# A change to a kernel

A Trainium2 kernel in raw Bass. Each change is traced through the code before it is run; then its result is given, and at the end why.

## The inputs

From the reference program:

~~~python
kernel_name = 'mk_decoder_postln_d1_seqx_r8_cc8c5e'
~~~

The reference program's inputs, by name, type and shape:

~~~text
x: float32 [32, 64, 256]
ctx_2048: float32 [32, 64, 256]
L0_attn_w_project: float32 [768, 256]
L0_attn_w_out: float32 [256, 256]
L0_xattn_Wq: float32 [64, 64]
L0_xattn_bq: float32 [64]
L0_xattn_Wk: float32 [64, 64]
L0_xattn_bk: float32 [64]
L0_xattn_Wv: float32 [64, 64]
L0_xattn_bv: float32 [64]
L0_xattn_Wo: float32 [64, 64]
L0_xattn_bo: float32 [64]
L0_ffn_w1: float32 [1024, 256]
L0_ffn_b1: float32 [1024]
L0_ffn_ln_g: float32 [1024]
L0_ffn_ln_b: float32 [1024]
L0_ffn_w2: float32 [256, 1024]
L0_ffn_b2: float32 [256]
~~~

## The kernel

This version passes the check below. Parts that the changes do not touch are left out, as marked.

~~~python
from contextlib import ExitStack
import numpy as np
import concourse.bass as bass
from concourse import mybir
ALU = mybir.AluOpType
ACT = mybir.ActivationFunctionType
AXL = mybir.AxisListType
F32 = mybir.dt.float32
BF16 = mybir.dt.bfloat16
P = 128
D = 256
NPAIR = 16
SEQ = 64
SH, SD = 16, 16
XH, XC = 8, 8
INNER = 1024
# ... lines 17 to 25 left out
class Pair:
    def __init__(self, turn, off):
        self.turn, self.off = turn, off
        self.v = 2 * turn + off
        self.p = off % 2
        self.uses = turn + off // 2
    def plus(self, n):
        return Pair(self.turn, self.off + n)
class Event:
    def __init__(self, sem, steps):
        self.sem, self.steps = sem, steps
    def at(self, pair, step):
        return self.steps * pair.v + step
def build_layer(nc, x, xT, ctx, wpT, woT, xW, xB, rows, w1T, w2T, attn_tables, rotary_tables, out):
    with ExitStack() as outer:
# ... lines 41 to 68 left out
        XALL = sb("XALL", [P, NPAIR, D])
        ones = sb("ones", [P, P])
        wsum, wmean, winv = sb("wsum", [P, 2]), sb("wmean", [P, 2]), sb("winv", [P, 2])
        amax, sumsq, rms = sb("amax", [P, NPAIR]), sb("sumsq", [P, NPAIR]), sb("rms", [P, NPAIR])
        ceil1, inv1 = sb("ceil1", [P, NPAIR]), sb("inv1", [P, NPAIR])
        mul1, deq1 = sb("mul1", [P, NPAIR]), sb("deq1", [P, NPAIR])
        halves = sb("halves", [P, NPAIR])
        rnd, nrnd = sb("rnd", [P, 1]), sb("nrnd", [P, 1])
        US = sb("US", [P, 2, D])
        RD = sb("RD", [P, 16])
        AN = sb("AN", [P, 2, 2, SEQ])
# ... lines 80 to 91 left out
        XT = sb("XT", [P, 2, 2, P])
        C = sb("C", [P, 2, D])
        QK = sb("QK", [P, 4, P])
# ... lines 95 to 101 left out
        AO = sb("AO", [P, 2, P])
# ... lines 103 to 147 left out
        def wait(eng, ev, pair, step):
            eng.wait_ge(ev.sem, ev.at(pair, step))
        def carry_wait():
            nc.vector.tensor_copy(unused[:], half[:])
        def has(pair, back):
            return not isinstance(pair.v, int) or pair.v >= back
        def tile_at(i, n):
            return i.plus(n // 16), n % 16
        def u_transpose(pe, i, b, ps):
            wait(pe, u_sb, i, b + 1)
            for u in range(2):
                for s4 in range(2):
                    q = 2 * u + s4
                    last = nc.tensor.transpose(ps[:, P * q:P * q + P], US[:, s4, P * u:P * u + P], ident)
            last.then_inc(ut_ps.sem, 1)
        def att_transpose(pe, i, ps):
            wait(pe, u_nrm, i, 4)
            for u in range(2):
                last = nc.tensor.transpose(ps[:, P * u:P * u + P], AN[:, u].rearrange("p b c -> p (b c)"), ident)
            last.then_inc(at_ps.sem, 1)
# ... lines 168 to 175 left out
        def square_sum(act, i):
# ... lines 177 to 179 left out
            nc.scalar.activation(sqs[:].unsqueeze(1), XALL[:, bass.ds(i.v, 1), :], ACT.Square,
                                 accum_out=sumsq[:, bass.ds(i.v, 1)]).then_inc(s_sq, 1)
        def u_norm(dve, i, b, g):
# ... lines 183 to 189 left out
            nc.vector.reciprocal(RD[:].rearrange("p (u h) -> p u h", u=2).unsqueeze(3),
                                 sums[:, :, :, XC:XC + 1]).then_inc(u_nrm.sem, 1)
            wait(dve, u_nrm, i, 2 * b + 1)
            nc.vector.tensor_tensor(AN[:, :, b, :].rearrange("p u (h c) -> p u h c", c=XC), sums[:, :, :, 0:XC],
                                    RD[:].rearrange("p (u h) -> p u h", u=2).unsqueeze(3).broadcast_to([P, 2, XH, XC]),
                                    ALU.mult).then_inc(u_nrm.sem, 1)
        def norm2_stats(dve, i, g):
# ... lines 197 to 200 left out
            nc.vector.scalar_tensor_tensor(out=Y2[:].unsqueeze(1), in0=g_b[g][:, 0:D].unsqueeze(1), scalar=xb["o"],
                                           in1=XALL[:, bass.ds(i.v, 1), :], op0=ALU.add, op1=ALU.add).then_inc(ln2.sem, 1)
            wait(dve, ln2, i, 1)
            nc.vector.bn_stats(st2[:], Y2[:]).then_inc(ln2.sem, 1)
            wait(dve, ln2, i, 2)
            carry_wait()
            nc.vector.bn_aggr(mv2[:], st2[:]).then_inc(ln2.sem, 1)
        def norm2(dve, i):
            wait(dve, ln2, i, 5)
            nc.vector.tensor_scalar(XALL[:, bass.ds(i.v, 1), :], Y2[:].unsqueeze(1), mv2[:, 0:1], rs2[:, 1:2],
                                    ALU.subtract, ALU.mult).then_inc(ln2.sem, 1)
            wait(dve, ln2, i, 6)
            nc.vector.tensor_reduce(amax[:, bass.ds(i.v, 1)], XALL[:, bass.ds(i.v, 1), :], AXL.X, ALU.max,
                                    apply_absolute_value=True).then_inc(s_amax, 1)
        def rstd(pool, ev, i, mv, rs):
            wait(pool, ev, i, 3)
            nc.gpsimd.tensor_tensor(rs[:, 0:1], mv[:, 1:2], epsc[:], ALU.add).then_inc(ev.sem, 1)
            wait(pool, ev, i, 4)
            nc.gpsimd.tensor_tensor(rs[:, 1:2], rs[:, 0:1], half[:], ALU.pow).then_inc(ev.sem, 1)
        def bodies(eng, body):
            body(Pair(0, 0), first=True)
            with eng.Fori(0, 6) as turn:
                body(Pair(turn, 1))
                body(Pair(turn, 2))
            body(Pair(0, 13), selfs=False)
            body(Pair(0, 14), selfs=False, rotary=False)
            body(Pair(0, 15), selfs=False, rotary=False, last=True)
        @block.sync
        def _(sp):
            def load_x(a):
                if has(a, 2):
                    wait(sp, ln1, a.plus(-2), 1)
                sp.dma_start(X[:, a.p, :], x[bass.ds(a.v, 1)].rearrange("o p d -> (o p) d")).then_inc(ld_x[a.p], 16)
            def load_xT(a):
                if has(a, 2):
                    wait(sp, vs_ps, a.plus(-2), 1)
                sp.dma_start(XT[:, a.p], xT[bass.ds(a.v, 1)].rearrange("o p k t -> (o p) k t")).then_inc(ld_xT[a.p], 16)
            def load_c(j):
# ... lines 239 to 241 left out
                sp.dma_start(C[:, j.p, :], ctx[bass.ds(j.v, 1)].rearrange("o p d -> (o p) d")).then_inc(ld_c[j.p], 16)
# ... lines 243 to 272 left out
            p0, p1, p2 = (Pair(0, a) for a in range(3))
# ... lines 274 to 293 left out
            load_xT(Pair(0, 3))
# ... lines 295 to 307 left out
            def body(i, selfs=True, rotary=True, last=False, more=True):
# ... lines 309 to 314 left out
                if not last:
# ... lines 316 to 322 left out
                if not last:
# ... lines 324 to 328 left out
            body(Pair(0, 0))
            with sp.Fori(0, 5) as turn:
                body(Pair(turn, 1))
                body(Pair(turn, 2))
            body(Pair(0, 11))
            body(Pair(0, 12), more=False)
            body(Pair(0, 13), more=False, selfs=False)
            body(Pair(0, 14), more=False, selfs=False, rotary=False)
            body(Pair(0, 15), more=False, selfs=False, rotary=False, last=True)
# ... lines 338 to 342 left out
        def _(pe):
# ... lines 344 to 349 left out
            def qk_proj(a):
                pe.wait_ge(ld_xT[a.p], 16 * (a.uses + 1))
                ps = use(head_banks(a)[0], qk_sb, a, 1)
                for c in range(4):
                    for k in range(2):
                        last = nc.tensor.matmul(ps[:, P * c:P * c + P], wp[:, k, P * c:P * c + P],
                                                XT[:, a.p, k, :], start=k == 0, stop=k == 1)
                last.then_inc(qk_ps.sem, 1)
            def v_proj(a):
                ps = use(head_banks(a)[1], vs_sb, a, 3)
                for k in range(2):
                    last = nc.tensor.matmul(ps[:, 0:D], XT[:, a.p, k, :], wp[:, k, 2 * D:3 * D], start=k == 0, stop=k == 1)
                last.then_inc(vs_ps.sem, 1)
            def scores(a, chunks=(0, 1)):
                for c in chunks:
# ... lines 365 to 368 left out
                    for b in range(2):
                        last = nc.tensor.matmul(ps[SEQ * b:SEQ * b + SEQ, :], QK[:, c, SEQ * b:SEQ * b + SEQ],
                                                KM[:, c, :, SEQ * b:SEQ * b + SEQ],
                                                start=False, stop=True, skip_group_check=True)
                    last.then_inc(sc_ps.sem, 1)
            def transpose_p(a):
                wait(pe, s_norm, a, 1)
                for g in range(2):
                    ps = use(tail_banks(a)[1 - g], pt_sb, a, g + 1)
                    for j in range(4):
                        h = 2 * (4 * g + j)
                        last = nc.tensor.transpose(ps[:, P * j:P * j + P],
                                                   SP[:, h:h + 2, :].rearrange("p h s -> p (h s)"), ident)
                    last.then_inc(pt_ps.sem, 1)
            def self_pv(a):
# ... lines 384 to 387 left out
                for j in range(8):
                    for b in range(2):
                        col = P * (j // 4) + SEQ * b
                        last = nc.tensor.matmul(ps[32 * (j % 4):32 * (j % 4) + 32, col:col + SEQ],
                                                VM[:, b, 32 * j:32 * j + 32], PT[:, j, SEQ * b:SEQ * b + SEQ],
                                                start=True, stop=True)
                last.then_inc(ao_ps.sem, 1)
            def out_proj(a):
                ps = use(tail_banks(a)[0], ln1, a, 1)
                wait(pe, ao_sb, a, 1)
                for c in range(2):
                    last = nc.tensor.matmul(ps[:, 0:D], AO[:, c, :], wout[:, c, :], start=c == 0, stop=c == 1)
                last.then_inc(op_ps.sem, 1)
# ... lines 401 to 410 left out
            def xv_proj(v):
                pe.wait_ge(ld_c[v.p], 16 * (v.uses + 1))
                ps = use(g_b[0], xv_sb, v, 1)
                for s in range(2):
                    last = nc.tensor.matmul(ps[:, P * s:P * s + P], C[:, v.p, P * s:P * s + P], xw["v"],
                                            start=True, stop=True)
                last.then_inc(xv_ps.sem, 1)
            def max_tile(i, n):
# ... lines 419 to 424 left out
                for e in range(2):
                    h = 2 * hp + e
                    last = nc.tensor.matmul(mx_b[n % 2][:, D * e:D * e + D],
                                            QA[0:K_MAX, 2 * i.p + b, h, P * u:P * u + P],
                                            KA[0:K_MAX, 2 * i.p + b, h, :], start=True, stop=True)
                last.then_inc(mx_ps.sem, 1)
# ... lines 431 to 435 left out
            def exp_tile(i, n):
                b, (s4, sc, hp) = n // 8, ((n // 4) % 2, (n // 2) % 2, n % 2)
# ... lines 438 to 441 left out
                for e in range(2):
                    h = 4 * s4 + 2 * hp + e
                    last = nc.tensor.matmul(e_b[n % 2][:, D * e:D * e + D],
                                            KA[0:K_EXP, 2 * i.p + b, h, P * sc:P * sc + P],
                                            QA[0:K_EXP, 2 * i.p + b, h, :], start=True, stop=True)
                last.then_inc(e_ps.sem, 1)
            def pv_tile(i, n):
                b, (s4, sc, hp) = n // 8, ((n // 4) % 2, (n // 2) % 2, n % 2)
                if n % 8 == 0:
                    wait(pe, xv_sb, i, 1)
                    if has(i, 1):
                        wait(pe, u_sb, i.plus(-1), b + 1)
                wait(pe, e_sb, i, n + 1)
                for e in range(2):
                    j = 2 * hp + e
                    last = nc.tensor.matmul(u_b[b][32 * j:32 * j + 32, D * s4:D * s4 + D],
                                            VA[:, i.p, sc, b, 4 * s4 + j, :], PB[:, n % 4, e, :],
                                            start=sc == 0, stop=sc == 1)
                last.then_inc(pv.sem, 1)
            def weight_total(g):
                use(g_b[g], Event(s_wq, 0), Pair(0, 0), 1)
                pe.wait_ge(s_wabs, 2)
                nc.tensor.matmul(g_b[g][:, 0:2], ones[:], wsum[:], start=True, stop=True).then_inc(s_wtot, 1)
            p0, p1, p2 = (Pair(0, a) for a in range(3))
# ... lines 466 to 476 left out
            transpose_p(p0)
            self_pv(p0)
            out_proj(p0)
            scores(p1)
            rotary_proj("q", g_b[1], p0)
            qk_proj(p2)
            v_proj(p2)
            xv_proj(p0)
            transpose_p(p1)
            self_pv(p1)
            out_proj(p1)
            scores(p2)
            rotary_proj("q", e_b[1], p1)
            wait(pe, ro_sb["k"], p1, 2)
            for n in range(8):
                max_tile(p0, n)
            max_transpose(p0, 0, 1)
            for n in range(8, AHEAD):
                max_tile(p0, n)
            wait(pe, ro_sb["q"], p1, 2)
            wait(pe, sc_sub, p2, 4)
            def body(i, first=False, selfs=True, rotary=True, last=False):
                a, j = i.plus(3), i.plus(2)
                if not first:
                    prev = i.plus(-1)
                    if has(i, 14) and isinstance(i.v, int):
                        last_read[g_b[0].name] = (u_nrm.sem, u_nrm.at(prev, 2))
                        last_read[g_b[1].name] = (mt_sb.sem, mt_sb.at(i, 1)) if i.v > 14 else (s_wq, 1)
                    else:
                        last_read[g_b[0].name] = (sc_sub.sem, sc_sub.at(j, 4))
                        last_read[g_b[1].name] = (sc_sub.sem, sc_sub.at(j, 2))
                for s in range(16):
                    nxt, n = tile_at(i, s + AHEAD)
# ... lines 510 to 515 stand in the diff
                        u_transpose(pe, prev, 1, use(g_b[1], u_nrm, prev, 4))
                    if s == 2:
                        max_transpose(i, 1, 0)
                    if s == 3 and rotary:
                        transpose_p(j)
                    if s == 4 and rotary:
                        self_pv(j)
                    if s == 5 and rotary:
                        out_proj(j)
                    if s == 5 and not first:
                        att_transpose(pe, prev, use(g_b[1], at_sb, prev, 1))
                    if s == 7 and not first:
                        x_out_proj(pe, prev, use(g_b[0], ln2, prev, 1))
                    if s == 8 and rotary:
# ... lines 530 to 536 stand in the diff
                    if s == 12:
                        u_transpose(pe, i, 0, use(g_b[0], u_nrm, i, 2))
                        if not last:
                            max_transpose(i.plus(1), 0, 1)
                    if s == 13 and selfs:
                        scores(a, (0,))
                    if s == 13 and isinstance(i.v, int) and i.v == 13:
                        weight_total(1)
                    if s == 14 and selfs:
# ... lines 546 to 553 stand in the diff
                wait(act, qk_ps, a, 1)
                if has(a, 1):
                    wait(act, sc_ps, a.plus(-1), 2)
                    wait(act, km, a.plus(-1), 2)
                nc.scalar.activation(QK[:].rearrange("p c t -> p (c t)"), head_banks(a)[0][:, :], ACT.Copy).then_inc(qk_sb.sem, 1)
            def v_copy(a):
                wait(act, vs_ps, a, 1)
                if has(a, 1):
                    act.wait_ge(crossed, 32 * a.v)
                    wait(act, ao_ps, a.plus(-1), 1)
                nc.scalar.activation(VS[:], head_banks(a)[1][:, 0:D], ACT.Copy).then_inc(vs_sb.sem, 1)
                for b in range(2):
                    rows = slice(SEQ * b, SEQ * b + SEQ)
                    nc.scalar.activation(VM[rows, b].rearrange("p (j e f) -> p j e f", e=2, f=SD)[:, :, b],
                                         head_banks(a)[1][rows, 0:D].rearrange("p (j e f) -> p j e f", e=2, f=SD)[:, :, b],
                                         ACT.Copy).then_inc(vs_sb.sem, 1)
            def self_exp(a):
                wait(act, sc_sub, a, 4)
                flat = SP[:].rearrange("p h s -> p (h s)")
                nc.scalar.activation(flat, flat, ACT.Exp, scale=SD ** -0.5).then_inc(s_exp.sem, 1)
            def pt_copy(a):
                for g in range(2):
                    wait(act, pt_ps, a, g + 1)
                    if has(a, 1):
                        wait(act, ao_ps, a.plus(-1), 1)
                    nc.scalar.activation(PT[:, 4 * g:4 * g + 4, :].rearrange("p j t -> p (j t)"),
                                         tail_banks(a)[1 - g][:, :], ACT.Copy).then_inc(pt_sb.sem, 1)
            def ao_copy(a):
                wait(act, ao_ps, a, 1)
                if has(a, 1):
                    wait(act, op_ps, a.plus(-1), 1)
                nc.scalar.activation(AO[:].rearrange("p c t -> p (c t)"), tail_banks(a)[1][:, 0:D], ACT.Copy).then_inc(ao_sb.sem, 1)
            def mt_copy(i, b, g):
                wait(act, mt_ps, i, b + 1)
# ... lines 588 to 597 left out
            def u_copy(i, b):
                wait(act, pv, i, 8 * b + 8)
                if b == 1:
                    wait(act, ut_ps, i, 1)
                elif has(i, 1):
                    wait(act, ut_ps, i.plus(-1), 2)
                nc.scalar.activation(US[:].rearrange("p s t -> p (s t)"), u_b[b][:, :], ACT.Copy).then_inc(u_sb.sem, 1)
            def x_keep(a):
                wait(act, ln1, a, 6)
                nc.scalar.activation(XALL[:, bass.ds(a.v, 1), :], X1[:].unsqueeze(1), ACT.Copy).then_inc(ln1.sem, 1)
            def weight_sum(k):
                act.wait_ge(ld_ffn, 32)
                nc.scalar.activation((w1q, w2q)[k][:].rearrange("p k n -> p (k n)"), (w1f, w2f)[k][:], ACT.Abs,
                                     accum_out=wsum[:, k:k + 1]).then_inc(s_wabs, 1)
            def weight_round(k):
                act.wait_ge(s_wq, 2)
                nc.scalar.activation((w1f, w2f)[k][:], (w1f, w2f)[k][:], ACT.Identity, bias=rnd[:],
                                     scale=winv[:, k:k + 1]).then_inc(s_wround, 1)
            p0, p1, p2 = (Pair(0, a) for a in range(3))
            act.wait_ge(s_init, NINIT)
            nc.scalar.activation(QA[:].rearrange("p a h t -> p (a h t)").bitcast(F32), zero[:].broadcast_to([P, 4 * XH * D // 2]),
                                 ACT.Copy).then_inc(s_pad, 1)
            qk_copy(p0)
            v_copy(p0)
            qk_copy(p1)
            self_exp(p0)
            pt_copy(p0)
            ao_copy(p0)
            v_copy(p1)
            x_keep(p0)
            self_exp(p1)
            qk_copy(p2)
            pt_copy(p1)
            ao_copy(p1)
            v_copy(p2)
            x_keep(p1)
            self_exp(p2)
            mt_copy(p0, 0, 1)
            def body(i, first=False, selfs=True, rotary=True, last=False):
# ... lines 637 to 642 stand in the diff
                        mt_copy(i, 1, 0)
                    if s == 3 and rotary:
                        pt_copy(j)
                    if s == 4 and rotary:
                        ao_copy(j)
                    if s == 5 and not first:
                        at_copy(act, i.plus(-1), 1)
                    if s == 7 and rotary:
                        x_keep(j)
                    if s == 8:
                        u_copy(i, 0)
                    if s == 13 and not first:
                        square_sum(act, i.plus(-1))
                    if s == 11 and selfs:
                        v_copy(a)
                    if s == 12 and not last:
                        mt_copy(i.plus(1), 0, 1)
                    if s == 15 and selfs:
                        self_exp(a)
                    if isinstance(i.v, int) and i.v == 13 and s in (7, 9):
# ... lines 663 to 670 stand in the diff
                if has(a, 1):
                    wait(eng, sc_ps, a.plus(-1), 2)
                ops.tensor_tensor(KM[:, c], QK[:, 2 + c, :].unsqueeze(1).broadcast_to([P, 8, P]),
                                  kmask.unsqueeze(2).broadcast_to([P, 8, P]), ALU.mult).then_inc(km.sem, 1)
        def self_norm(eng, ops, a):
            wait(eng, s_sum, a, 2)
            ops.tensor_tensor(SP[:], SP[:], srec[:].unsqueeze(2).broadcast_to([P, SH, SEQ]),
                              ALU.mult).then_inc(s_norm.sem, 1)
        def split_parts(eng, ops, n, j):
            ev = split[n]
            wait(eng, ro_sb[n], j, 2)
            a, b = rot[n][:, 0, :], rot[n][:, 1, :]
            ops.tensor_tensor(full[n][:], a, b, ALU.add).then_inc(ev.sem, 1)
            if has(j, 1):
                eng.wait_ge(stored[n][1 - j.p], 16 * (j.plus(-1).uses + 1))
            p0, p1, p2 = PART_SLOT[n]
            ops.tensor_tensor(part[n][:, p0, :], a, b, ALU.add).then_inc(ev.sem, 1)
            wait(eng, ev, j, 2)
            ops.tensor_tensor(part[n][:, p1, :], full[n][:], part[n][:, p0, :], ALU.subtract).then_inc(ev.sem, 1)
            wait(eng, ev, j, 3)
            ops.tensor_tensor(full[n][:], full[n][:], part[n][:, p0, :], ALU.subtract).then_inc(ev.sem, 1)
            wait(eng, ev, j, 4)
            ops.tensor_tensor(part[n][:, p2, :], full[n][:], part[n][:, p1, :], ALU.subtract).then_inc(ev.sem, 1)
        @block.vector
        def _(dve):
            def minus_max(a, chunks=(0, 1)):
                for c in chunks:
                    sc = head_banks(a)[1 - c][:, :].rearrange("p (h s) -> p h s", s=SEQ)
                    wait(dve, sc_ps, a, c + 1)
                    nc.vector.tensor_reduce(smax[:, 8 * c:8 * c + 8], sc, AXL.X, ALU.max).then_inc(sc_sub.sem, 1)
                    wait(dve, sc_sub, a, 2 * c + 1)
                    if has(a, 1):
                        wait(dve, pt_ps, a.plus(-1), 2)
                    nc.vector.tensor_tensor(SP[:, 8 * c:8 * c + 8, :], sc,
                                            smax[:, 8 * c:8 * c + 8].unsqueeze(2).broadcast_to([P, 8, SEQ]),
                                            ALU.subtract).then_inc(sc_sub.sem, 1)
            def self_sum(a):
# ... lines 708 to 710 left out
                nc.vector.tensor_reduce(ssum[:], SP[:], AXL.X, ALU.add).then_inc(s_sum.sem, 1)
                wait(dve, s_sum, a, 1)
                nc.vector.reciprocal(srec[:], ssum[:]).then_inc(s_sum.sem, 1)
            def norm1_stats(a):
                wait(dve, op_ps, a, 1)
                dve.wait_ge(ld_x[a.p], 16 * (a.uses + 1))
                nc.vector.tensor_tensor(Y1[:], tail_banks(a)[0][:, 0:D], X[:, a.p, :], ALU.add).then_inc(ln1.sem, 1)
                wait(dve, ln1, a, 1)
                nc.vector.bn_stats(st1[:], Y1[:]).then_inc(ln1.sem, 1)
                wait(dve, ln1, a, 2)
                carry_wait()
                nc.vector.bn_aggr(mv1[:], st1[:]).then_inc(ln1.sem, 1)
            def norm1(a):
# ... lines 724 to 727 left out
                nc.vector.tensor_scalar(X1[:], Y1[:], mv1[:, 0:1], rs1[:, 1:2], ALU.subtract, ALU.mult).then_inc(ln1.sem, 1)
            def rotate(n, bank, j):
# ... lines 730 to 732 left out
                for m, tab in ((0, cos), (1, sin)):
                    nc.vector.scalar_tensor_tensor(out=rot[n][:, m, :], in0=bank[:, D * m:D * m + D],
                                                   scalar=xb[n + "AB"[m]], in1=tab[:],
                                                   op0=ALU.add, op1=ALU.mult).then_inc(ro_sb[n].sem, 1)
            def xv_bias(v):
# ... lines 738 to 741 left out
                nc.vector.tensor_tensor(
                    dst, g_b[0][:, 0:D].rearrange("p (q h c) -> p q h c", q=4, h=XH),
                    bvr.rearrange("p (h c) -> p h c", h=XH).unsqueeze(1).broadcast_to([P, 4, XH, XC]),
                    ALU.add).then_inc(xv_sb.sem, 1)
# ... lines 746 to 753 left out
            def negate(i, b):
# ... lines 755 to 759 left out
                nc.vector.tensor_scalar(NM[:, 0, :], MX[:, b].rearrange("p h u -> p (h u)"), -1.0, None, ALU.mult).then_inc(negm.sem, 1)
                wait(dve, negm, i, 2 * b + 1)
                nc.vector.scalar_tensor_tensor(out=NM[:, 1, :], in0=MX[:, b].rearrange("p h u -> p (h u)"), scalar=-1.0, in1=NM[:, 0, :],
                                               op0=ALU.mult, op1=ALU.subtract).then_inc(negm.sem, 1)
# ... lines 764 to 771 left out
            def weight_scale():
                dve.wait_ge(s_wtot, 1)
                nc.vector.tensor_scalar(wmean[:], g_b[1][:, 0:2], 1.0 / (D * INNER), 1e-5, ALU.mult, ALU.max).then_inc(s_wq, 1)
# ... lines 775 to 784 left out
            nc.vector.tensor_copy(maskb[:], mask.unsqueeze(1).broadcast_to([P, 8, SEQ])).then_inc(s_tab, 1)
            p0, p1, p2 = (Pair(0, a) for a in range(3))
# ... lines 787 to 797 left out
            rotate("q", g_b[1], p0)
            split_parts(dve, nc.vector, "q", p0)
            self_sum(p1)
            self_norm(dve, nc.vector, p1)
            dve.wait_ge(s_ones, 1)
            xv_bias(p0)
            norm1_stats(p1)
            norm1(p1)
            minus_max(p2)
            rotate("q", e_b[1], p1)
            for n in range(8):
                max_tile(p0, n)
            negate(p0, 0)
            for n in range(8, AHEAD):
                max_tile(p0, n)
            def body(i, first=False, selfs=True, rotary=True, last=False):
                a, j = i.plus(3), i.plus(2)
                for s in range(16):
                    nxt, n = tile_at(i, s + AHEAD)
                    if not last or s + AHEAD < 16:
                        max_tile(nxt, n)
                        if n % 8 == 7:
                            negate(nxt, n // 8)
                    if s == 0 and rotary:
                        self_sum(j)
                    if s == 1 and not first:
                        u_norm(dve, i.plus(-1), 1, 1)
                    if s == 5 and rotary:
                        norm1_stats(j)
                    if s == 6 and rotary:
                        norm1(j)
                    if s == 7 and not first:
                        norm2_stats(dve, i.plus(-1), 0)
                    if s == 8 and rotary:
# ... lines 832 to 838 stand in the diff
                    if s == 12:
                        u_norm(dve, i, 0, 0)
                    if s == 13 and selfs:
                        minus_max(a, (0,))
                    if s == 14 and selfs:
                        minus_max(a, (1,))
                    if s == 14 and isinstance(i.v, int) and i.v == 13:
                        weight_scale()
                    if s in (5, 9) and isinstance(i.v, int) and i.v == 14:
                        weight_clip(0, s // 4 - 1)
                    if s in (3, 7) and last:
                        weight_clip(1, s // 4)
            bodies(dve, body)
        @block.gpsimd
        def _(pool):
            nc.gpsimd.memset(KA[96:128].rearrange("p a h t -> p (a h t)"), 1.0).then_inc(s_pad, 1)
            pool.wait_ge(s_pad, NPAD)
            p0, p1, p2 = (Pair(0, a) for a in range(3))
            pool.wait_ge(ld_att, 16)
            pool.wait_ge(s_init, NINIT)
            split_parts(pool, nc.gpsimd, "k", p0)
            k_mask(pool, nc.gpsimd, p1)
            rstd(pool, ln1, p0, mv1, rs1)
            split_parts(pool, nc.gpsimd, "k", p1)
            k_mask(pool, nc.gpsimd, p2)
            rstd(pool, ln1, p1, mv1, rs1)
            split_parts(pool, nc.gpsimd, "q", p1)
            def body(i, first=False, selfs=True, rotary=True, last=False):
                a, j = i.plus(3), i.plus(2)
                if rotary:
                    self_norm(pool, nc.gpsimd, j)
                if selfs:
                    k_mask(pool, nc.gpsimd, a)
# ... lines 872 to 874 left out
                if not first:
# ... lines 876 to 881 left out
        H = sb("H", [P, NPAIR, INNER])
# ... lines 883 to 887 left out
        def bodies1(eng, body):
            for t in range(5):
                body(Pair(0, t), [t - k >= 0 for k in range(4)])
            with eng.Fori(0, 5) as turn:
                body(Pair(turn, 5), [True] * 4)
                body(Pair(turn, 6), [True] * 4)
            for t in range(15, 19):
                body(Pair(0, t), [t - k < NPAIR for k in range(4)])
# ... lines 896 to 905 left out
        def _(dve):
# ... lines 907 to 909 left out
            def factors(cols, n):
                c = cols
                nc.vector.tensor_scalar(sumsq[:, c], sumsq[:, c], 1.0 / D, EPS, ALU.mult, ALU.add).then_inc(s_pow, 1)
# ... lines 913 to 915 left out
                link(nc.vector.tensor_tensor(ceil1[:, c], amax[:, c], rms[:, c], ALU.mult), 5 * n + 1)
                link(nc.vector.tensor_scalar(ceil1[:, c], ceil1[:, c], 1e-5, None, ALU.max), 5 * n + 2)
                link(nc.vector.reciprocal(inv1[:, c], ceil1[:, c]), 5 * n + 3)
                link(nc.vector.scalar_tensor_tensor(out=mul1[:, c], in0=inv1[:, c], scalar=127.0, in1=rms[:, c],
                                                    op0=ALU.mult, op1=ALU.mult), 5 * n + 4)
                link(nc.vector.tensor_scalar(deq1[:, c], ceil1[:, c], wmean[:, 0:1], 1.0 / 127.0, ALU.mult, ALU.mult), 5 * n + 5)
            pair = Pair(0, NPAIR - 1)
            factors(slice(0, NPAIR - 1), 0)
            def body(i, on):
# ... lines 925 to 928 left out
                if on[0]:
# ... lines 930 to 933 left out
                if on[2]:
# ... lines 935 to 938 left out
                    nc.vector.scalar_tensor_tensor(out=YB[:, k.p, :], in0=f_b[k.p][:], scalar=deq1[:, bass.ds(k.v, 1)],
                                                   in1=b1r, op0=ALU.mult, op1=ALU.add).then_inc(f_sb.sem, 1)
                if at(i, 4):
                    dve.wait_ge(s_sq, NPAIR)
                    factors(slice(NPAIR - 1, NPAIR), 1)
            bodies1(dve, body)
        @block.gpsimd
        def _(pool):
            pool.wait_ge(s_pow, 1)
            nc.gpsimd.tensor_tensor(rms[:, 0:NPAIR - 1], sumsq[:, 0:NPAIR - 1], halves[:, 0:NPAIR - 1], ALU.pow).then_inc(s_pow, 1)
            rstd(pool, ln2, Pair(0, NPAIR - 1), mv2, rs2)
            pool.wait_ge(s_pow, 3)
            nc.gpsimd.tensor_tensor(rms[:, NPAIR - 1:NPAIR], sumsq[:, NPAIR - 1:NPAIR], halves[:, 0:1], ALU.pow).then_inc(s_pow, 1)
        @block.tensor
        def _(pe):
            pair = Pair(0, NPAIR - 1)
            def body(i, on):
# ... lines 956 to 960 left out
                if on[0]:
# ... lines 962 to 967 left out
                if on[1]:
# ... lines 969 to 979 left out
        def _(act):
            pair = Pair(0, NPAIR - 1)
            def body(i, on):
# ... lines 983 to 986 left out
                if on[0]:
                    if at(i, 0):
                        act.wait_ge(s_st, 5)
                    if at(i, NPAIR - 1):
# ... lines 991 to 993 left out
                    nc.scalar.activation(QF[:, i.p, :].unsqueeze(1), XALL[:, bass.ds(i.v, 1), :], ACT.Identity,
                                         bias=rnd[:], scale=mul1[:, bass.ds(i.v, 1)]).then_inc(qf.sem, 1)
                if on[3]:
                    j = i.plus(-3)
                    wait(act, f_sb, j, 1)
                    nc.scalar.activation(H[:, bass.ds(j.v, 1), :], YB[:, j.p, :].unsqueeze(1), ACT.Silu).then_inc(silu.sem, 1)
                if on[0]:
                    wait(act, qt_ps, i, 1)
                    if has(i, 2):
                        wait(act, f_ps, i.plus(-2), 1)
                    nc.scalar.activation(QT[:, i.p].rearrange("p k t -> p (k t)"), t_b[i.p][:, 0:D],
                                         ACT.Copy).then_inc(qt_sb.sem, 1)
            bodies1(act, body)
        b1_mem.close()
        b2_mem = outer.enter_context(ExitStack())
        es = b2_mem
        G = sb("G", [P, 2, INNER])
        N = sb("N", [P, 2, INNER])
        XB = sb("XB", [P, 2, D])
        SQ = sb("SQ", [P, INNER])
        Q2 = sb("Q2", [P, 2, INNER])
        Q2T = sb("Q2T", [P, 2, 8, P], BF16)
        sth, mvh, rsh = sb("sth", [P, 2, 12]), sb("mvh", [P, 2, 2]), sb("rsh", [P, 2, 2])
        sc = sb("sc", [P, 2, 9])
        Z, stz, mvz, rsz = sb("Z", [P, 2, D]), sb("stz", [P, 2, 6]), sb("mvz", [P, 2, 2]), sb("rsz", [P, 2, 2])
        O = sb("O", [P, 2, D])
        gelu, hn, rh, shift = event("gelu"), event("hn", 3), event("rh", 2), event("shift")
        zs, zg, yn, ymax, sqr = event("zs"), event("zg"), event("yn"), event("ymax"), event("sqr")
        fac, rq = event("fac", 5), event("rq")
        qd, q2_ps, q2_sb = event("qd"), event("q2_ps", 2), event("q2_sb", 2)
        xb2, z_ps, zn, rz = event("xb2"), event("z_ps"), event("zn", 4), event("rz", 2)
        st_o = [sem(f"st_o{p}") for p in range(2)]
        r_b = [es.enter_context(nc.psum_tensor(f"r_b{n}", [P, INNER], F32)) for n in range(2)]
        z_b = [bank(f"z_b{n}") for n in range(2)]
        block = es.enter_context(nc.Block())
        def bodies2(eng, body):
            for t in range(7):
                body(Pair(0, t), [t - k >= 0 for k in range(5)])
            with eng.Fori(0, 4) as turn:
                body(Pair(turn, 7), [True] * 5)
                body(Pair(turn, 8), [True] * 5)
            for t in range(15, 20):
                body(Pair(0, t), [t - k < NPAIR for k in range(5)])
        @block.scalar
        def _(act):
            def body(i, on):
                if on[0]:
                    if has(i, 2):
                        wait(act, zs, i.plus(-2), 1)
                    nc.scalar.activation(G[:, i.p, :].unsqueeze(1), H[:, bass.ds(i.v, 1), :], ACT.Gelu).then_inc(gelu.sem, 1)
                if on[3]:
                    j = i.plus(-3)
                    wait(act, fac, j, 4)
                    if has(j, 2):
                        wait(act, q2_ps, j.plus(-2), 2)
                    nc.scalar.activation(Q2[:, j.p, :], N[:, j.p, :], ACT.Identity, bias=rnd[:],
                                         scale=sc[:, j.p, 6:7]).then_inc(qd.sem, 1)
                if on[1]:
                    k = i.plus(-1)
                    wait(act, shift, k, 1)
                    if has(k, 2):
                        wait(act, qd, k.plus(-2), 1)
                    nc.scalar.activation(N[:, k.p, :], G[:, k.p, :], ACT.Identity, bias=sc[:, k.p, 8:9],
                                         scale=rsh[:, k.p, 1:2]).then_inc(zs.sem, 1)
                if on[2]:
                    j = i.plus(-2)
                    wait(act, yn, j, 1)
                    if has(j, 1):
                        wait(act, sqr, j.plus(-1), 1)
                    if has(j, 2):
                        wait(act, fac, j.plus(-2), 1)
                    nc.scalar.activation(SQ[:], N[:, j.p, :], ACT.Square, accum_out=sc[:, j.p, 0:1]).then_inc(sqr.sem, 1)
                if on[3]:
                    j = i.plus(-3)
                    for c in range(2):
                        wait(act, q2_ps, j, c + 1)
                        if has(j, 2):
                            wait(act, z_ps, j.plus(-2), 1)
                        nc.scalar.activation(Q2T[:, j.p, 4 * c:4 * c + 4].rearrange("p k t -> p (k t)"),
                                             r_b[j.p][:, 512 * c:512 * c + 512],
                                             ACT.Identity, bias=nrnd[:]).then_inc(q2_sb.sem, 1)
            bodies2(act, body)
        @block.gpsimd
        def _(pool):
            def power(ev, i, mv, rs, ready, step):
                wait(pool, ready, i, step)
                nc.gpsimd.tensor_tensor(rs[:, i.p, 0:1], mv[:, i.p, 1:2], epsc[:], ALU.add).then_inc(ev.sem, 1)
                wait(pool, ev, i, 1)
                nc.gpsimd.tensor_tensor(rs[:, i.p, 1:2], rs[:, i.p, 0:1], halves[:, 0:1], ALU.pow).then_inc(ev.sem, 1)
            def body(i, on):
                if on[0]:
                    power(rh, i, mvh, rsh, hn, 3)
                if on[1]:
                    k = i.plus(-1)
                    wait(pool, zs, k, 1)
                    nc.gpsimd.tensor_tensor(N[:, k.p, :], N[:, k.p, :], gam, ALU.mult).then_inc(zg.sem, 1)
                if on[2]:
                    j = i.plus(-2)
                    wait(pool, fac, j, 1)
                    nc.gpsimd.tensor_tensor(sc[:, j.p, 3:4], sc[:, j.p, 2:3], halves[:, 0:1], ALU.pow).then_inc(rq.sem, 1)
                if on[4]:
                    power(rz, i.plus(-4), mvz, rsz, zn, 3)
                if on[3]:
                    j = i.plus(-3)
                    if has(j, 2):
                        wait(pool, zn, j.plus(-2), 1)
                    nc.gpsimd.tensor_tensor(XB[:, j.p, :].unsqueeze(1), XALL[:, bass.ds(j.v, 1), :],
                                            b2r.unsqueeze(1), ALU.add).then_inc(xb2.sem, 1)
            bodies2(pool, body)
        @block.tensor
        def _(pe):
            def body(i, on):
                if on[4]:
                    j = i.plus(-4)
                    wait(pe, q2_sb, j, 2)
                    if has(j, 2):
                        wait(pe, zn, j.plus(-2), 1)
                    for k in range(8):
                        m = nc.tensor.matmul(z_b[j.p][:, 0:D], Q2T[:, j.p, k, :], w2q[:, k, :], start=k == 0, stop=k == 7)
                    m.then_inc(z_ps.sem, 1)
                if on[3]:
                    j = i.plus(-3)
                    wait(pe, qd, j, 1)
                    if has(j, 2):
                        wait(pe, q2_sb, j.plus(-2), 2)
                    for k in range(8):
                        t = nc.tensor.transpose(r_b[j.p][:, P * k:P * k + P], Q2[:, j.p, P * k:P * k + P], ident)
                        if k % 4 == 3:
                            t.then_inc(q2_ps.sem, 1)
            bodies2(pe, body)
        @block.vector
        def _(dve):
            def body(i, on):
                if on[1]:
                    k = i.plus(-1)
                    wait(dve, rh, k, 2)
                    nc.vector.scalar_tensor_tensor(out=sc[:, k.p, 8:9], in0=mvh[:, k.p, 0:1], scalar=-1.0, in1=rsh[:, k.p, 1:2],
                                                   op0=ALU.mult, op1=ALU.mult).then_inc(shift.sem, 1)
                if on[0]:
                    wait(dve, gelu, i, 1)
                    for c in range(2):
                        nc.vector.bn_stats(sth[:, i.p, 6 * c:6 * c + 6], G[:, i.p, 512 * c:512 * c + 512]).then_inc(hn.sem, 1)
                    wait(dve, hn, i, 2)
                    carry_wait()
                    nc.vector.bn_aggr(mvh[:, i.p, :], sth[:, i.p, :]).then_inc(hn.sem, 1)
                if on[2]:
                    j = i.plus(-2)
                    wait(dve, zg, j, 1)
                    nc.vector.tensor_tensor(N[:, j.p, :], N[:, j.p, :], bet, ALU.add).then_inc(yn.sem, 1)
                    wait(dve, yn, j, 1)
                    nc.vector.tensor_reduce(sc[:, j.p, 1:2], N[:, j.p, :], AXL.X, ALU.max,
                                            apply_absolute_value=True).then_inc(ymax.sem, 1)
# ... lines 1146 to 1162 stand in the diff
                    nc.vector.tensor_scalar(sc[:, j.p, 4:5], sc[:, j.p, 1:2], sc[:, j.p, 3:4], 1e-5,
                                            ALU.mult, ALU.max).then_inc(fac.sem, 1)
                    wait(dve, fac, j, 2)
                    nc.vector.reciprocal(sc[:, j.p, 5:6], sc[:, j.p, 4:5]).then_inc(fac.sem, 1)
                    wait(dve, fac, j, 3)
                    nc.vector.tensor_scalar(sc[:, j.p, 6:7], sc[:, j.p, 5:6], sc[:, j.p, 3:4], 127.0,
# ... lines 1169 to 1174 stand in the diff
                        dve.wait_ge(st_o[z.p], 16 * z.uses)
                    nc.vector.tensor_scalar(O[:, z.p, :], Z[:, z.p, :], mvz[:, z.p, 0:1], rsz[:, z.p, 1:2],
                                            ALU.subtract, ALU.mult).then_inc(zn.sem, 1)
            bodies2(dve, body)
        @block.sync
        def _(sp):
            def store(j):
                wait(sp, zn, j, 4)
                sp.dma_start(out[bass.ds(j.v, 1)].rearrange("o p d -> (o p) d"), O[:, j.p, :]).then_inc(st_o[j.p], 16)
            with sp.Fori(0, NPAIR // 2) as turn:
                store(Pair(turn, 0))
                store(Pair(turn, 1))
            for p in range(2):
                sp.wait_ge(st_o[p], 16 * (NPAIR // 2))
def kernel(x, ctx_2048, L0_attn_w_project, L0_attn_w_out, L0_xattn_Wq, L0_xattn_bq, L0_xattn_Wk, L0_xattn_bk,
           L0_xattn_Wv, L0_xattn_bv, L0_xattn_Wo, L0_xattn_bo, L0_ffn_w1, L0_ffn_b1, L0_ffn_ln_g, L0_ffn_ln_b,
           L0_ffn_w2, L0_ffn_b2):
    import concourse.bacc as bacc
    from concourse.bass_utils import run_bass_kernel_spmd
    def flat(a):
        return np.ascontiguousarray(np.asarray(a))
    x = np.asarray(x)
    chan = np.arange(XH * XC).reshape(XH, XC)
    plain = chan.T.reshape(-1)
    swap = chan.reshape(XH, 2, XC // 2)[:, ::-1].reshape(XH, XC).T.reshape(-1)
    inv_freq = (np.float32(1.0) / np.float32(10000.0) ** (np.arange(0, XC, 2, dtype=np.float32) / np.float32(XC)))
    angle = np.arange(D, dtype=np.float32)[:, None] * inv_freq[None, :].astype(np.float32)
    angle = np.concatenate([angle, angle], axis=-1).T
    sign = np.where(np.arange(XC) < XC // 2, -1.0, 1.0).astype(np.float32)[:, None]
    cos = np.tile(np.repeat(np.cos(angle), XH, axis=0), (2, 1))
    sin = np.tile(np.repeat(np.sin(angle) * sign, XH, axis=0), (2, 1))
    mask = np.where(np.arange(SEQ)[None, :] > (np.arange(P) % SEQ)[:, None], MASK, 0.0)
    kmask = np.arange(P)[:, None] // SD == np.arange(8)[None, :]
# ... lines 1208 to 1212 left out
    arrays = {
        "x": flat(x).reshape(NPAIR, P, D),
        "xT": flat(x.reshape(NPAIR, P, 2, P).transpose(0, 3, 2, 1)),
        "ctx": flat(ctx_2048).reshape(NPAIR, P, D),
# ... lines 1217 to 1227 left out
    aps["out"] = nc.dram_tensor("out_y", (NPAIR, P, D), F32, kind="ExternalOutput").ap()
# ... lines 1229 to 1231 left out
~~~

## The check

Each version is built for the chip and then run in the instruction-level simulator with its race detector on. The run must end, and the outputs must be finite and agree with the reference within bounds. A version can fail by a data race, a semaphore race, a deadlock, NaN or inf, wrong values, a read of memory that it has not written, or a refusal by the build. The simulator fills memory that was never written with NaN and refuses most reads of bytes that still belong to an earlier tile.

## Change 1, to the kernel above

~~~diff
--- before.py
+++ after.py
@@ -510,6 +510,8 @@
                     if not last or s + AHEAD < 16:
                         max_tile(nxt, n)
                     exp_tile(i, s)
+                    if s == 0 and not first:
+                        pv_tile(prev, 15)
                     if s == 0 and selfs:
                         qk_proj(a)
                     if s == 1 and not first:
@@ -530,7 +532,7 @@
                         rotary_proj("q", g_b[1], j)
                     if s == 6 and rotary:
                         rotary_proj("k", g_b[1], j)
-                    if s == 10 and not last:
+                    if s == 9 and not last:
                         xv_proj(i.plus(1))
                     if s == 11 and selfs:
                         v_proj(a)
@@ -546,8 +548,8 @@
                         scores(a, (1,))
                     if s:
                         pv_tile(i, s - 1)
-                pv_tile(i, 15)
             bodies(pe, body)
+            pv_tile(Pair(0, NPAIR - 1), 15)
         @block.scalar
         def _(act):
             def qk_copy(a):
@@ -637,6 +639,8 @@
                 a, j = i.plus(3), i.plus(2)
                 for s in range(16):
                     exp_tile(i, s)
+                    if s == 0 and not first:
+                        u_copy(i.plus(-1), 1)
                     if s == 0 and selfs:
                         qk_copy(a)
                     if s == 2:
@@ -663,8 +667,8 @@
                         weight_sum((s - 7) // 2)
                     if isinstance(i.v, int) and i.v == 14 and s in (1, 3):
                         weight_round((s - 1) // 2)
-                u_copy(i, 1)
             bodies(act, body)
+            u_copy(Pair(0, NPAIR - 1), 1)
         def k_mask(eng, ops, a):
             wait(eng, qk_sb, a, 1)
             for c in range(2):
@@ -832,7 +836,7 @@
                         rotate("q", g_b[1], j)
                     if s == 6 and rotary:
                         rotate("k", g_b[1], j)
-                    if s == 10 and not last:
+                    if s == 9 and not last:
                         xv_bias(i.plus(1))
                     if s == 11 and not first:
                         norm2(dve, i.plus(-1))
@@ -1146,17 +1150,6 @@
                     wait(dve, sqr, j, 1)
                     nc.vector.tensor_scalar(sc[:, j.p, 2:3], sc[:, j.p, 0:1], 1.0 / INNER, EPS,
                                             ALU.mult, ALU.add).then_inc(fac.sem, 1)
-                if on[4]:
-                    z = i.plus(-4)
-                    wait(dve, z_ps, z, 1)
-                    wait(dve, xb2, z, 1)
-                    nc.vector.scalar_tensor_tensor(out=Z[:, z.p, :], in0=z_b[z.p][:, 0:D], scalar=sc[:, z.p, 7:8], in1=XB[:, z.p, :],
-                                                   op0=ALU.mult, op1=ALU.add).then_inc(zn.sem, 1)
-                    wait(dve, zn, z, 1)
-                    nc.vector.bn_stats(stz[:, z.p, :], Z[:, z.p, :]).then_inc(zn.sem, 1)
-                    wait(dve, zn, z, 2)
-                    carry_wait()
-                    nc.vector.bn_aggr(mvz[:, z.p, :], stz[:, z.p, :]).then_inc(zn.sem, 1)
                 if on[2]:
                     wait(dve, rq, j, 1)
                     wait(dve, ymax, j, 1)
@@ -1169,6 +1162,17 @@
                                             ALU.mult, ALU.mult).then_inc(fac.sem, 1)
                     nc.vector.tensor_scalar(sc[:, j.p, 7:8], sc[:, j.p, 4:5], wmean[:, 1:2], 1.0 / 127.0,
                                             ALU.mult, ALU.mult).then_inc(fac.sem, 1)
+                if on[4]:
+                    z = i.plus(-4)
+                    wait(dve, z_ps, z, 1)
+                    wait(dve, xb2, z, 1)
+                    nc.vector.scalar_tensor_tensor(out=Z[:, z.p, :], in0=z_b[z.p][:, 0:D], scalar=sc[:, z.p, 7:8], in1=XB[:, z.p, :],
+                                                   op0=ALU.mult, op1=ALU.add).then_inc(zn.sem, 1)
+                    wait(dve, zn, z, 1)
+                    nc.vector.bn_stats(stz[:, z.p, :], Z[:, z.p, :]).then_inc(zn.sem, 1)
+                    wait(dve, zn, z, 2)
+                    carry_wait()
+                    nc.vector.bn_aggr(mvz[:, z.p, :], stz[:, z.p, :]).then_inc(zn.sem, 1)
                 if on[4]:
                     wait(dve, rz, z, 2)
                     if has(z, 2):
~~~

### Trace

1. Hunks in order.
 - PE: `pv_tile(prev, 15)` moves to s == 0 of the next body (u_b[1], PB slot 3, pv). A copy for pair 15 follows `bodies`.
 - PE: `xv_proj` moves from s == 10 to 9 (g_b[0], xv_ps).
 - ACT: `u_copy(prev, 1)` moves to s == 0 of the next body (US, u_sb). A copy for pair 15 follows `bodies`.
 - DVE: `xv_bias` moves from s == 10 to 9 (g_b[0], VA).
 - DVE, last phase: the first `on[4]` block (Z, stz, mvz, sc column 7, zn) moves below the second `on[2]` block, which writes sc columns 4 to 7.

2. Can the late pv_tile close a cycle? In body 1, PE issues exp_tile(1,0), then pv_tile(0,15), which waits e_sb(0,16). ACT made that in body 0 at s == 15. ACT runs exp_tile(1,0), then u_copy(0,1), which waits pv(0,16) and ut_ps(0,1); the latter came from s == 12 of body 0. PE's u_transpose(0,1) at s == 1 waits u_sb(0,2). Every producer precedes its consumer, so no cycle appears in the printed lines.

3. Counts and slots: pv(0,16) is still raised before pv(1,1), since pv_tile(1,0) sits at s == 1. PB slot 3 is next filled by exp tile (1,3), after PE has passed s == 0. u_b[1] is next written by pv_tile(1,8) at s == 9, behind `wait(pe, u_sb, i.plus(-1), b + 1)`, value 2 of pair 0. Tile 15 has sc = 1, so start is False; the exp matmul in between writes e_b, another bank. In the loop, prev = Pair(turn,0) has p = 0 and v = 2*turn. Pair 15 is served after `bodies` on both queues. This part holds.

4. Does xv_proj at s == 9 hit a live g_b[0]? The preceding user is x_out_proj(prev) at s == 7, recorded with (ln2, 1), which norm2_stats raises at s == 7 on DVE. In body 0, the record is an earlier one and `use` still takes it. DVE's xv_bias moves to the same s. VA slot (i+1).p is that of i-1: DVE passed u_norm(i-1,1) at s == 1, which depends on the transpose of u_copy(i-1,1), hence on pv(i-1,16). The waits at the head of xv_bias are left out, but this chain suffices. In the first body there is no i-1. No fault here.

5. Last phase: does the move reverse a read and a write of sc? The read is `scalar=sc[:, z.p, 7:8]` with z = i-4. The write is `nc.vector.tensor_scalar(sc[:, j.p, 7:8], ...)` with j = i-2. The two differ by 2, so z.p == j.p. At t = 4, z = 0 and j = 2, both slot 0. Before the change, pair 0's factor was read first and pair 2's written afterwards. Now pair 2's factor is written into sc[:, 0, 7] and then read for pair 0.

6. Is that write at least ordered with the read? It raises fac to at(2,5) = 15. The waits in front of the read are `wait(dve, z_ps, z, 1)` and `wait(dve, xb2, z, 1)`, both for pair 0. z_ps(0) comes from PE after q2_sb(0); xb2(0) comes from Pool in body 3. Neither depends on fac 15. The last fac wait is (j,3) = 13, before the writes of columns 6 and 7. The write and the read are adjacent DVE instructions. The Trainium skill's page "VectorE: DVE Perf Modes" states that the DRAIN does not make a same-engine read-after-write safe, and that a [P,1] value used as the next op's scalar operand is read stale. So nothing orders the pair.

7. A middle trip: t = 7 has z = 3, j = 5, slot 1, same pattern. At t = 17, z = 13 and j = 15. At t = 18 and 19 `on[2]` is false, so those trips are free of it; by then sc column 7 holds the factors of pairs 14 and 15, as needed. Pairs 0 to 13 would use the wrong pair's factor if the write lands in time, giving finite wrong values.

8. Other effects of the move: Pool's rz waits zn 3, now later, but Pool has already issued rq(j) before it, so DVE's `wait(dve, rq, j, 1)` is met. xb2(z) came a body earlier. No hang.

9. Weighing: the sc column 7 conflict is met at t = 4 on every schedule, with no semaphore between write and read. With the race detector on, the unordered access should be reported before outputs are compared. Wrong values would follow if same-engine order were accepted. The forecast is a data race on sc.

Verdict before the run: it fails with a data race (chance of passing: 3 in 100).

### Result

The version failed with a data race.

~~~text
RaceCondition: Single-core race (core 0)
READ(sc) without proper synchronization with prior op WRITE(sc) which is DVE instruction #854, but this READ is only synchronized with DVE instructions through #852.
Prior Instruction I-5267 : DVE TensorScalarPtr out=[dt.float32@sc_set+7:[[18, 128], [1, 1]]] in=[dt.float32@sc_set+4:[[18, 128], [1, 1]], dt.float32@wmean_set+1:[[2, 128], [1, 1]], 0.007874015748031496] op0=AluOpType.mult reverse0=False op1=AluOpType.mult reverse1=False apply_transpose=False is_tensor_scalar_addr=False is_scalar_tensor_tensor=False is_tensor_tensor_scan=False negate_second_output=False  update:S[fac]++1
Current Instruction I-5270 : DVE TensorScalarPtr wait:S[xb2]>=1 out=[dt.float32@Z_set:[[512, 128], [1, 256]]] in=[dt.float32@z_b0_set:[[512, 128], [1, 256]], dt.float32@sc_set+7:[[18, 128], [1, 1]], dt.float32@XB_set:[[512, 128], [1, 256]]] op0=AluOpType.mult reverse0=False op1=AluOpType.add reverse1=False apply_transpose=False is_tensor_scalar_addr=False is_scalar_tensor_tensor=True is_tensor_tensor_scan=False negate_second_output=False  update:S[zn]++1
~~~

## Trying a fix

Steps 5 and 6 found it. #854, incrementing `fac`, writes the new pair's `sc_set+7`; the reported reader, incrementing `zn`, is synchronized only through #852 and wants the old factor. The write must follow the read, so only the `sc[:, j.p, 7:8]` instruction moves below the Z block, which stays where the change put it.

~~~diff
--- before.py
+++ after.py
@@ -1161,6 +1161,4 @@
                     nc.vector.tensor_scalar(sc[:, j.p, 6:7], sc[:, j.p, 5:6], sc[:, j.p, 3:4], 127.0,
                                             ALU.mult, ALU.mult).then_inc(fac.sem, 1)
-                    nc.vector.tensor_scalar(sc[:, j.p, 7:8], sc[:, j.p, 4:5], wmean[:, 1:2], 1.0 / 127.0,
-                                            ALU.mult, ALU.mult).then_inc(fac.sem, 1)
                 if on[4]:
                     z = i.plus(-4)
@@ -1174,4 +1172,7 @@
                     carry_wait()
                     nc.vector.bn_aggr(mvz[:, z.p, :], stz[:, z.p, :]).then_inc(zn.sem, 1)
+                if on[2]:
+                    nc.vector.tensor_scalar(sc[:, j.p, 7:8], sc[:, j.p, 4:5], wmean[:, 1:2], 1.0 / 127.0,
+                                            ALU.mult, ALU.mult).then_inc(fac.sem, 1)
                 if on[4]:
                     wait(dve, rz, z, 2)
~~~

The old factor is read first, and the waits on `zn` 1 and 2 put that read before the new write. `fac` keeps five increments per pair in the same order; no wait names step 5, and ACT needs only step 4. Column 6 is rewritten before `z_ps` is awaited, but the `sqr` wait already follows ACT's read of the old value. The remaining risk is a later fault in the moved block that the first report hid. Chance of passing: 93 in 100.

The patched version passed the check.

The run confirms the order of the `sc` column 7 read and write in the simulator; the patched version was not run on a chip. The patch cures the fault and gives up only the early column 7 write. "ACT needs only step 4" is false: ACT also has `wait(act, fac, j.plus(-2), 1)`. The first-phase hunks passed with the rest, but no run tested them alone.

## Why change 1 failed

The deciding rule is that a slot shared by pairs two apart must be read for the older pair before the younger one overwrites it. It comes from the slot arithmetic; that this same-engine read after write was without proper synchronization comes from the message, and that the DRAIN does not make a same-engine read-after-write safe comes from the VectorE skill page.

Before the change, the Z block stood first, and `wait(dve, zn, z, 1)` completed its read. Pair 0's own write, fac 5, was covered by trip 3's `wait(dve, fac, j, 2)`, value 7.

A chip can be harmed (not run). A landed write gives pair 0 the factor of pair 2, while a stale read would happen to give the right one. A semaphore alone would make the wrong factor certain.

The trace in hindsight. The forecast was right. Step 5 decided it by finding both slots equal at trip 4, and step 6 by showing that no wait covers the write. Step 7's range also recounts: z runs from 0 to 13 over trips 4 to 17. The PB slot reuse in step 3 and the words "`use` still takes it" in step 4 rest on left-out lines. The patched version keeps the moved `pv_tile`, `u_copy`, `xv_proj` and `xv_bias`, and passed with them.

To carry over. When a block moves past another on one engine in a software pipeline with two slots, compare the slots of stages two pairs apart: a read moved below the later pair's write gets the wrong pair's value, or races where no wait covers that write.
